# A change to a kernel

A Trainium2 kernel in raw Bass. Each change is traced through the code before it is run; then its result is given, and at the end why.

## The inputs

The reference program's inputs, by name, type and shape:

~~~text
x: float32 [128, 64, 128]
ctx_1024: float32 [128, 64, 128]
mask_1xS2_if1: int32 [1, 64]
L0_xattn_ln1_g: float32 [128]
L0_xattn_ln1_b: float32 [128]
L0_xattn_w_qkv: float32 [384, 128]
L0_xattn_w_prj1: float32 [128, 128]
L0_xattn_b_prj1: float32 [128]
L0_xattn_ln2_g: float32 [128]
L0_xattn_ln2_b: float32 [128]
L0_xattn_w_q: float32 [128, 128]
L0_xattn_w_kv: float32 [256, 128]
L0_xattn_w_prj2: float32 [128, 128]
L0_xattn_b_prj2: float32 [128]
L0_xattn_ln3_g: float32 [128]
L0_xattn_ln3_b: float32 [128]
L0_xattn_w_fc1: float32 [512, 128]
L0_xattn_b_fc1: float32 [512]
L0_xattn_w_fc2: float32 [128, 512]
L0_xattn_b_fc2: float32 [128]
L1_xattn_norm_w: float32 [128]
L1_xattn_Wq: float32 [128, 128]
L1_xattn_Wkv: float32 [256, 128]
L1_xattn_Wo: float32 [128, 128]
L2_xattn_Wqkv: float32 [128, 384]
L2_xattn_Wo1: float32 [128, 128]
L2_xattn_bo1: float32 [128]
L2_xattn_g1: float32 [128]
L2_xattn_b1: float32 [128]
L2_xattn_Wq: float32 [128, 128]
L2_xattn_Wk: float32 [128, 128]
L2_xattn_Wv: float32 [128, 128]
L2_xattn_Wo2: float32 [128, 128]
L2_xattn_bo2: float32 [128]
L2_xattn_g2: float32 [128]
L2_xattn_b2: float32 [128]
L2_xattn_W1: float32 [128, 512]
L2_xattn_bf1: float32 [512]
L2_xattn_W2: float32 [512, 128]
L2_xattn_bf2: float32 [128]
L2_xattn_g3: float32 [128]
L2_xattn_b3: float32 [128]
L3_xattn_Wqkv: float32 [128, 384]
L3_xattn_bqkv: float32 [384]
L3_xattn_Wos: float32 [128, 128]
L3_xattn_bos: float32 [128]
L3_xattn_Wq: float32 [128, 128]
L3_xattn_bq: float32 [128]
L3_xattn_Wkv: float32 [128, 256]
L3_xattn_bkv: float32 [256]
L3_xattn_Woc: float32 [128, 128]
L3_xattn_boc: float32 [128]
L3_xattn_W1: float32 [128, 512]
L3_xattn_b1: float32 [512]
L3_xattn_W2: float32 [512, 128]
L3_xattn_b2: float32 [128]
~~~

## The kernel

This version passes the check below. Parts that the changes do not touch are left out, as marked.

~~~python
from contextlib import ExitStack
import numpy as np
import concourse.bass as bass
from concourse import mybir
F32 = mybir.dt.float32
BF16 = mybir.dt.bfloat16
I32 = mybir.dt.int32
ALU = mybir.AluOpType
ACT = mybir.ActivationFunctionType
AX_X = mybir.AxisListType.X
P = 128
SEQS, LEN, DIM = 128, 64, 128
HEADS, HD = 16, 8
HID = 512
PAIRS = SEQS * LEN // P
STREAMS = 16
ROUNDS = PAIRS // STREAMS
LAYERS = 7
PER_ROUND = LAYERS * STREAMS
UNITS = PER_ROUND * ROUNDS
QUADS, SLOTS = 4, 4
HALVES = 2
HCH = HID // P
RING = 4
LAG = 1
QKV, TURN_IN, STATS = 2, 3, 4
VALUES, TURN_OUT, OUT = 2, 3, 4
MLP_TURN, UP, DOWN = 5, 6, 7
FIRST = 24
SCALE = float(HD) ** -0.5
MASKED = -1e30
MLP_H_STEP = 5
L0_SELF, L0_CROSS, L1_CROSS, L2_SELF, L2_CROSS, L3_SELF, L3_CROSS = range(LAYERS)
CROSS = {L0_CROSS, L1_CROSS, L2_CROSS, L3_CROSS}
PRE_NORM = {L0_SELF: 1e-5, L0_CROSS: 1e-5, L1_CROSS: 1e-6, L3_SELF: 1e-6, L3_CROSS: 1e-6}
POST_NORM = {L2_SELF: (0, 1e-5), L2_CROSS: (1, 1e-5)}
MLP = {L0_CROSS: 0, L2_CROSS: 1, L3_CROSS: 2}
MLP_PRE_NORM = {L0_CROSS: 1e-5, L3_CROSS: 1e-6}
MLP_POST_NORM = {L2_CROSS: (2, 1e-6)}
GELU = {L0_CROSS: ACT.Gelu, L2_CROSS: ACT.Gelu, L3_CROSS: ACT.Gelu_apprx_tanh}
MASK = {L0_SELF: 0, L2_SELF: 1, L2_CROSS: 2}
QK_BIAS = {L0_SELF: 12, L0_CROSS: 14, L3_SELF: 16, L3_CROSS: 18}
N_BIAS = 20
KV_ROW, KV_HOME = 2 * SLOTS * P, SLOTS - 1
Q_COLS, K_COLS, V_COLS = slice(0, P), slice(P, 2 * P), slice(2 * P, 3 * P)
CTX_TURN, H_TURN, ATTN_TURN, MLP_TURNED = range(4)
def stream_of(j):
    return j % STREAMS
def behind(j):
    return LAG * STREAMS * (j % 2)
def layer_of(j):
    return (j - behind(j)) % PER_ROUND // STREAMS
def round_of(j):
    return (j - behind(j)) // PER_ROUND
def in_program(n):
    return behind(n) <= n < UNITS + behind(n)
def exists(r, j):
    return not isinstance(r, int) or in_program(PER_ROUND * r + j)
def has_mlp(r, j):
    return exists(r, j) and layer_of(j) in MLP
def turns_of(n):
    return [part for part, there in ((H_TURN, in_program(n + TURN_IN)), (ATTN_TURN, in_program(n - TURN_OUT)),
                                     (MLP_TURNED, in_program(n - MLP_TURN) and layer_of(n - MLP_TURN) in MLP))
            if there]
class Norm:
    def __init__(self, sb, name, eps, steps, root):
        self.stats = sb(f"{name}_stats", [P, RING, 6])
        self.mean_var = sb(f"{name}_mean_var", [P, RING, 2])
        self.mean_sq = sb(f"{name}_mean_sq", [P, RING])
        self.var_eps = sb(f"{name}_var_eps", [P, RING])
        self.rstd = sb(f"{name}_rstd", [P, RING])
        self.normed = sb(f"{name}_normed", [P, RING, DIM])
        self.eps, self.steps, self.root = eps, steps, root
class Signal:
    def __init__(self, sem, per_layer=1, ring=1):
        self.sem = sem
        self.per_layer = [per_layer.get(layer, 0) if isinstance(per_layer, dict) else per_layer
                          for layer in range(LAYERS)]
        self.ring = ring
        self.round = STREAMS // ring * sum(self.per_layer)
        self.table = {}
    def total(self, n):
        if n not in self.table:
            self.table[n] = sum(self.per_layer[layer_of(i)] for i in range(n % self.ring, n + 1, self.ring)
                                if in_program(i))
        return self.table[n]
    def at(self, r, j, m=None):
        short = 0 if m is None else m - self.per_layer[layer_of(j)]
        if isinstance(r, int):
            return self.total(PER_ROUND * r + j) + short
        return r * self.round + (self.total(j) + short)
class PhaseSignal:
    def __init__(self, sem, happens):
        self.sem, self.happens = sem, happens
        self.table = {}
    def total(self, n):
        if n not in self.table:
            self.table[n] = sum(self.happens(i) for i in range(-STATS, n + 1))
        return self.table[n]
    def at(self, r, j):
        if isinstance(r, int):
            return self.total(PER_ROUND * r + j)
        return r * PER_ROUND + self.total(j)
def build(nc, a, out):
    ctx = ExitStack()
    with ctx:
        def sb(name, shape, dt=F32):
            return ctx.enter_context(nc.sbuf_tensor(name, shape, dt))
        def sem(name):
            return ctx.enter_context(nc.semaphore(name))
        def signal(name, per_layer=1, ring=1):
            return Signal(sem(name), per_layer, ring)
        ident = sb("ident", [P, P])
        half_ident = sb("half_ident", [P, 2, LEN], BF16)
        half_mask = sb("half_mask", [P, 2, 3, LEN], BF16)
# ... lines 116 to 151 left out
        x = sb("x", [P, STREAMS, DIM])
        x_bias = sb("x_bias", [P, STREAMS, DIM])
        ctx_t = sb("ctx_t", [P, STREAMS, P])
        qkv_rows = sb("qkv_rows", [P, RING, 3, P])
        k_slots = sb("k_slots", [P, RING, SLOTS, P])
        v_ones = sb("v_ones", [P, RING, 2, 32, HEADS // 2])
        zeros = sb("zeros", [P, KV_ROW])
        kv_dram = nc.dram_tensor("kv_dram", (RING, (P + 1) * KV_ROW), F32).ap()
        row_max = sb("row_max", [P, HEADS])
        shifted = sb("shifted", [P, 2, HALVES, 512])
        probs = sb("probs", [P, HALVES, 4, P])
# ... lines 163 to 169 left out
        rope_a = sb("rope_a", [P, 2, P])
        rope_b = sb("rope_b", [P, 2, P])
        def banks(name, n=1):
            return ctx.enter_context(nc.psum_tensor(name, [P, n, 512] if n > 1 else [P, 512], F32))
# ... lines 174 to 176 left out
        ps_wide = banks("ps_wide")
        ps_turn = banks("ps_turn")
# ... lines 179 to 182 left out
        setup_mem = sem("setup_mem")
# ... lines 184 to 186 left out
        def turns_there(n):
            return 1 if turns_of(n) else 0
# ... lines 189 to 199 left out
        turns_ready = PhaseSignal(sem("turns_ready"), turns_there)
# ... lines 201 to 205 left out
        attn_ready = signal("attn_ready")
# ... lines 207 to 211 left out
        pre_steps = signal("pre_steps", {n: 2 if n == L1_CROSS else 1 for n in PRE_NORM})
        rope_steps = signal("rope_steps", {L1_CROSS: 4})
        rope_ready = signal("rope_ready", {L1_CROSS: 1})
        twice = {n: 32 if n == L1_CROSS else 16 for n in range(LAYERS)}
        kv_written = [signal(f"kv_written{c}", twice, RING) for c in range(RING)]
        k_landed = [signal(f"k_landed{c}", 16, RING) for c in range(RING)]
        v_landed = [signal(f"v_landed{c}", 32, RING) for c in range(RING)]
        zeroed = sem("zeroed")
        rows_cleared = sem("rows_cleared")
        probs_ready = signal("probs_ready", HALVES)
        pv_copied = signal("pv_copied")
        turned_copied = PhaseSignal(sem("turned_copied"), turns_there)
        gelu_ready = signal("gelu_ready", with_mlp)
        rows_ready = signal("rows_ready", {n: 1 for n in range(LAYERS) if n != L1_CROSS})
        rope_v_ready = signal("rope_v_ready", {L1_CROSS: 1})
        post_rstd = signal("post_rstd", {n: 5 for n in POST_NORM})
        mlp_rstd = signal("mlp_rstd", {n: 3 for n in MLP_PRE_NORM})
# ... lines 229 to 233 left out
        pre_rstd = signal("pre_rstd", {n: 2 if n == L1_CROSS else 3 for n in PRE_NORM})
# ... lines 235 to 239 left out
        x_bias_ready = signal("x_bias_ready")
        mlp_x_bias_ready = signal("mlp_x_bias_ready", with_mlp)
        def k_windows(c):
            lead = KV_HOME * P
            rows = kv_dram[c, lead:lead + P * KV_ROW].rearrange("(m x) -> m x", x=SLOTS * KV_ROW)
            return rows[:, 0:SLOTS * (KV_ROW - P)].rearrange("m (s y) -> m s y", s=SLOTS)[:, :, 0:SLOTS * P]
        def kv_rows(c):
            return kv_dram[c, 0:P * KV_ROW].rearrange("(p n x) -> p n x", n=2 * SLOTS, x=P)
        x_dram = a["x"].rearrange("(r n two) t c -> r n (two t) c", two=2, n=STREAMS)
        ctx_dram = a["ctx_1024"].rearrange("(r n two) t c -> r n (two t) c", two=2, n=STREAMS)
        out_dram = out.rearrange("(r n two) t c -> r n (two t) c", two=2, n=STREAMS)
        def of_round(dram, r, s):
            if isinstance(r, int):
                return dram[r, s]
            return dram[bass.ds(r, 1), s, :, :].rearrange("r p c -> (r p) c")
        BODY = range(FIRST, FIRST + PER_ROUND)
        LAST = range(FIRST, PER_ROUND + LAG * STREAMS + DOWN + 2)
        def rounds(eng, phase):
            for j in range(-STATS, FIRST):
                phase(0, j)
            with eng.Fori(0, ROUNDS - 1) as r:
                for j in BODY:
                    phase(r, j)
            for j in LAST:
                phase(ROUNDS - 1, j)
        def pre_source(j):
            return (x_in if layer_of(j) == L0_SELF else x)[:, stream_of(j), :]
        def turned_parts(r, j):
            if isinstance(r, int):
                return turns_of(PER_ROUND * r + j)
            return [H_TURN, ATTN_TURN] + ([MLP_TURNED] if layer_of(j - MLP_TURN) in MLP else [])
        def load_count(r, j):
            return r * 16 + 16 * (round_of(j) + 1)
        def first_round(r, j):
            return isinstance(r, int) and PER_ROUND * r + j < STREAMS + behind(j)
        def attention_x(layer):
            return post_x_ready if layer in POST_NORM else residual_done
        def last_x(layer):
            if layer in MLP:
                return mlp_post_x_ready if layer in MLP_POST_NORM else mlp_residual_done
            return attention_x(layer)
        def col(name, lo=0):
            return a[name][lo:lo + P].unsqueeze(1)
        def row(name):
            return a[name].unsqueeze(0).to_broadcast([P, DIM])
        def chunks(name, n):
            return a[name].rearrange("(n p) c -> p n c", p=P) if n > 1 else a[name]
# ... lines 287 to 299 left out
        N_FIRST = len(loads)
# ... lines 301 to 329 left out
        N_LOADS = len(loads)
        def load_constants(eng, which):
            for n in range(which, N_LOADS, 3):
                done = (first_in_pool if n < N_FIRST else consts_in_pool) if which == 2 else \
                       (first_in if n < N_FIRST else consts_in)
                eng.dma_start(*loads[n]).then_inc(done, 16)
        pool_first, pool_all = len(range(2, N_FIRST, 3)), len(range(2, N_LOADS, 3))
        def wait_first_loads(eng):
            eng.wait_ge(first_in, 16 * (N_FIRST - pool_first))
            eng.wait_ge(first_in_pool, 16 * pool_first)
        def wait_other_loads(eng):
            eng.wait_ge(consts_in, 16 * (N_LOADS - N_FIRST - (pool_all - pool_first)))
            eng.wait_ge(consts_in_pool, 16 * (pool_all - pool_first))
        def by_row(cols):
            return cols.rearrange("p (g d n) -> p g n d", n=SLOTS, d=HD)
        def by_head(cols):
            return cols.rearrange("p (g n d) -> p g n d", n=SLOTS, d=HD)
        def by_parity(cols):
            return cols.rearrange("p (e d h) -> p h e d", e=2, d=HD)
        def by_pair(cols):
            return cols.rearrange("p (h e d) -> p h e d", e=2, d=HD)
        scaled_to = [(by_row(w_q[:, 0, :]), 0), (by_row(w_k[:, 0, :]), 0), (by_parity(w_v[:, 0, :]), 0),
# ... lines 352 to 356 left out
        def setup_psum(n):
            bank = ps_scores[:, n // 4, :] if n < 4 * QUADS else ps_scores_t[:, :]
            return bank[:, (n % 4) * P:(n % 4 + 1) * P]
        N_MEM = 13
        STORED_0 = 1
        with nc.Block() as block:
            @block.sync
            def _(sp):
                load_constants(sp, 0)
                def spread(r, j):
                    c = j % RING
                    rows = kv_rows(c)
                    if layer_of(j) == L1_CROSS:
                        sp.wait_ge(rope_ready.sem, rope_ready.at(r, j))
                        sp.dma_start(rows[:, KV_HOME, :], qkv_rows[:, c, 1, :]).then_inc(kv_written[c].sem, 16)
                        sp.wait_ge(rope_v_ready.sem, rope_v_ready.at(r, j))
                        sp.dma_start(rows[:, KV_HOME + SLOTS, :], qkv_rows[:, c, 2, :]).then_inc(kv_written[c].sem, 16)
                    else:
                        sp.wait_ge(rows_ready.sem, rows_ready.at(r, j))
                        sp.dma_start(rows[:, KV_HOME::SLOTS, :], qkv_rows[:, c, 1:3, :]).then_inc(kv_written[c].sem, 16)
                    sp.wait_ge(kv_written[c].sem, kv_written[c].at(r, j))
                    sp.dma_start(k_slots[:, c, :, :], k_windows(c)).then_inc(k_landed[c].sem, 16)
                    v_home = rows[:, KV_HOME + SLOTS, :].rearrange("(b k) x -> k b x", b=2)
                    for e in range(2):
                        sp.dma_start(v_ones[64 * e:64 * e + 64, c, :, HD * e:HD * e + HD, :],
                                     v_home[:, :, 64 * e:64 * e + 64]).then_inc(v_landed[c].sem, 16)
                def load_next(r, j, n):
                    s = stream_of(j)
                    sp.wait_ge(x_bias_ready.sem, x_bias_ready.at(r, j))
                    sp.dma_start(x_in[:, s, :], of_round(x_dram, n, s)).then_inc(x_loaded[s], 16)
                    sp.wait_ge(turns_ready.sem, turns_ready.at(r, j - TURN_IN))
                    sp.dma_start(ctx_in[:, s, :], of_round(ctx_dram, n, s)).then_inc(ctx_loaded[s], 16)
                def store(r, j, n):
                    s = stream_of(j)
                    sp.wait_ge(mlp_residual_done.sem, mlp_residual_done.at(r, j))
                    sp.dma_start(of_round(out_dram, n, s), x[:, s, :]).then_inc(stored[s], 16)
                sp.wait_ge(zeroed, 1)
                for c in range(RING):
                    sp.dma_start(kv_rows(c).rearrange("p n x -> p (n x)"), zeros[:, :]).then_inc(rows_cleared, 16)
                for s in [*range(0, STREAMS, 2), *range(1, STREAMS, 2)]:
                    sp.dma_start(x_in[:, s, :], x_dram[0, s]).then_inc(x_loaded[s], 16)
                    sp.dma_start(ctx_in[:, s, :], ctx_dram[0, s]).then_inc(ctx_loaded[s], 16)
                sp.wait_ge(rows_cleared, 16 * RING)
                def phase(r, j, this, following):
                    if exists(r, j + QKV):
                        spread(r, j + QKV)
                    i = j - FIRST
                    if following is not None and i >= 0 and layer_of(i) == L0_SELF and in_program(i):
                        load_next(r, i, following)
                    i = j - DOWN - 1
                    if exists(r, i) and layer_of(i) == L3_CROSS:
                        store(r, i, this)
                for j in range(-STATS, FIRST):
                    phase(0, j, 0, None)
                with sp.Fori(0, ROUNDS - 1) as r:
                    this, following = sp.snap(r + 0), sp.snap(r + 1)
                    for j in BODY:
                        phase(r, j, this, following)
                for j in LAST:
                    phase(ROUNDS - 1, j, ROUNDS - 1, None)
                for s in range(STREAMS):
                    sp.wait_ge(stored[s], 16 * ROUNDS + STORED_0)
            @block.gpsimd
            def _(pool):
                load_constants(pool, 2)
                pool.memset(zeros[:, :], 0.0).then_inc(zeroed, 1)
                pool.memset(b_o_rows[:, L1_CROSS, :], 0.0).then_inc(setup_mem, 1)
                pool.memset(biases[:, N_BIAS - len(QK_BIAS) * 2:], 0.0).then_inc(setup_mem, 1)
                pool.memset(bias_wide[:, :], 0.0).then_inc(setup_mem, 1)
# ... lines 426 to 431 left out
                def inverse_root(r, j, norm):
                    b = j % RING
                    var = norm.mean_sq[:, b:b + 1] if layer_of(j) == L1_CROSS else norm.mean_var[:, b, 1:2]
                    pool.wait_ge(norm.steps.sem, norm.steps.at(r, j))
                    pool.tensor_tensor(norm.var_eps[:, b:b + 1], var, eps[norm.eps[layer_of(j)]][:, :],
                                       ALU.add).then_inc(norm.root.sem, 1)
                    pool.wait_ge(norm.root.sem, norm.root.at(r, j, 1))
                    pool.tensor_tensor(norm.rstd[:, b:b + 1], norm.var_eps[:, b:b + 1], minus_half[:, :],
                                       ALU.pow).then_inc(norm.root.sem, 1)
                def normalised(r, j, norm, src, rms=False):
                    b = j % RING
                    if not rms:
                        pool.tensor_tensor(norm.normed[:, b, :], src, norm.mean_var[:, b, 0:1]
                                           .to_broadcast([P, DIM]), ALU.subtract).then_inc(norm.root.sem, 1)
                        src = norm.normed[:, b, :]
                    pool.wait_ge(norm.root.sem, norm.root.at(r, j, 2 if rms else 3))
                    return pool.tensor_tensor(norm.normed[:, b, :], src, norm.rstd[:, b:b + 1]
                                              .to_broadcast([P, DIM]), ALU.mult)
                def pre_norm_end(r, j):
                    layer = layer_of(j)
                    if layer in PRE_NORM:
                        inverse_root(r, j, pre_norm)
                        normalised(r, j, pre_norm, pre_source(j), rms=layer == L1_CROSS) \
                            .then_inc(h_ready.sem, 1)
                def mlp_norm_end(r, j):
                    if layer_of(j) in MLP_PRE_NORM:
                        inverse_root(r, j, mlp_norm)
                        normalised(r, j, mlp_norm, x[:, stream_of(j), :]) \
                            .then_inc(mlp_h_ready.sem, MLP_H_STEP)
                def post_norm_end(r, j, norm, g, ready):
                    s, b = stream_of(j), j % RING
                    inverse_root(r, j, norm)
                    normalised(r, j, norm, x[:, s, :]).then_inc(norm.root.sem, 1)
                    pool.wait_ge(norm.root.sem, norm.root.at(r, j, 4))
                    pool.tensor_tensor(norm.normed[:, b, :], norm.normed[:, b, :], post_g[:, g, :],
                                       ALU.mult).then_inc(norm.root.sem, 1)
                    pool.wait_ge(norm.root.sem, norm.root.at(r, j, 5))
                    pool.tensor_tensor(x[:, s, :], norm.normed[:, b, :], post_b[:, g, :],
                                       ALU.add).then_inc(ready.sem, 1)
                def attention_bias(r, j):
                    layer, s = layer_of(j), stream_of(j)
                    if layer == L0_SELF:
                        pool.wait_ge(x_loaded[s], load_count(r, j))
                        src = x_in
                        if not first_round(r, j):
# ... lines 477 to 483 left out
                def mlp_bias(r, j):
                    layer, s = layer_of(j), stream_of(j)
                    pool.wait_ge(attention_x(layer).sem, attention_x(layer).at(r, j))
                    pool.tensor_tensor(x_bias[:, s, :], x[:, s, :], b_2_rows[:, MLP[layer], :],
                                       ALU.add).then_inc(mlp_x_bias_ready.sem, 1)
                def phase(r, j):
                    out, down = j - OUT, j - DOWN
                    if exists(r, j + 1):
                        attention_bias(r, j + 1)
                    if exists(r, down) and layer_of(down) in MLP_POST_NORM:
                        post_norm_end(r, down, mlp_post_norm, MLP_POST_NORM[layer_of(down)][0], mlp_post_x_ready)
                    if exists(r, out) and layer_of(out) in POST_NORM:
                        post_norm_end(r, out, post_norm, POST_NORM[layer_of(out)][0], post_x_ready)
                    if has_mlp(r, out):
                        mlp_norm_end(r, out)
                        mlp_bias(r, out)
                    if exists(r, j + STATS):
                        pre_norm_end(r, j + STATS)
                rounds(pool, phase)
            @block.scalar
            def _(act):
                load_constants(act, 1)
                wait_other_loads(act)
                act.wait_ge(setup_mem, N_MEM)
                act.wait_ge(setup_dve, SETUP_DVE)
                def copy_turned(r, j):
                    act.wait_ge(turns_ready.sem, turns_ready.at(r, j))
                    if exists(r, j + TURN_IN) and layer_of(j + TURN_IN) == L0_SELF:
                        nc.scalar.copy(ctx_t[:, stream_of(j + TURN_IN), :], ps_turn[:, 0:P]).then_inc(ctx_turned, 1)
                    parts = turned_parts(r, j)
                    lo, hi = parts[0], parts[-1] + 1
                    nc.scalar.copy(turned[:, lo:hi, :], ps_turn[:, lo * P:hi * P]
                                   .rearrange("p (n t) -> p n t", t=P)).then_inc(turned_copied.sem, 1)
                def copy_rows(r, j):
                    act.wait_ge(qkv_ready.sem, qkv_ready.at(r, j))
                    nc.scalar.copy(qkv_rows[:, j % RING, :, :], ps_wide[:, 0:3 * P]
                                   .rearrange("p (n t) -> p n t", t=P)).then_inc(rows_ready.sem, 1)
                def copy_rope_v(r, j):
                    act.wait_ge(qkv_ready.sem, qkv_ready.at(r, j))
                    nc.scalar.copy(qkv_rows[:, j % RING, 2, :], ps_turn[:, 0:P]).then_inc(rope_v_ready.sem, 1)
                def copy_pv(r, j):
                    act.wait_ge(pv_ready.sem, pv_ready.at(r, j))
                    nc.scalar.copy(pv_sb[:, :, :], ps_out[:, 0:256].rearrange("p (u t) -> p u t", u=2)) \
                        .then_inc(pv_copied.sem, 1)
                def gelus(r, j):
                    act.wait_ge(hidden_ready.sem, hidden_ready.at(r, j))
                    nc.scalar.activation(gelu[:, :, :], ps_wide[:, :].rearrange("p (c t) -> p c t", c=HCH),
                                         GELU[layer_of(j)]).then_inc(gelu_ready.sem, 1)
                def exps(r, j, u):
                    act.wait_ge(scores_t_ready.sem, scores_t_ready.at(r, j, u + 1))
                    nc.scalar.activation(probs[:, u, :, :], ps_scores_t[:, :]
                                         .rearrange("p (h t) -> p h t", h=4), ACT.Exp,
                                         scale=SCALE).then_inc(probs_ready.sem, 1)
                def phase(r, j):
                    if exists(r, j - VALUES):
                        copy_pv(r, j - VALUES)
                    if exists(r, j - 1):
                        exps(r, j - 1, 0)
                    if exists(r, j + QKV):
                        if layer_of(j + QKV) == L1_CROSS:
                            copy_rope_v(r, j + QKV)
                        else:
                            copy_rows(r, j + QKV)
                    if exists(r, j - 1):
                        exps(r, j - 1, 1)
                    if has_mlp(r, j - UP):
                        gelus(r, j - UP)
                    if turned_parts(r, j):
                        copy_turned(r, j)
                rounds(act, phase)
            @block.tensor
            def _(pe):
# ... lines 556 to 563 left out
                ins.then_inc(setup_pe, 1)
                pe.wait_ge(setup_dve, SETUP_WIDE)
                for i, layer in enumerate((0, 5, 6)):
                    nc.tensor.matmul(ps_turn[:, i * P:(i + 1) * P], b_v_wide[:, i, :], w_o[:, layer, :],
                                     start=True, stop=True)
                ins = nc.tensor.matmul(ps_turn[:, 384:388], order[:, :], natural_b[:, :], start=True, stop=True)
                ins.then_inc(setup_pe, 1)
                pe.wait_ge(setup_dve, SETUP_BIAS)
                nc.tensor.transpose(ps_out[:, 0:P], bias_wide[:, :], ident[:, :]).then_inc(setup_pe, 1)
                pe.wait_ge(setup_dve, SETUP_DVE)
                pe.wait_ge(setup_mem, N_MEM)
                def scores(r, j):
                    layer, c = layer_of(j), j % RING
                    if layer == L1_CROSS:
                        pe.wait_ge(rope_ready.sem, rope_ready.at(r, j))
                    pe.wait_ge(k_landed[c].sem, k_landed[c].at(r, j))
                    pe.wait_ge(shifted_ready.sem, shifted_ready.at(r, j - 1))
                    for g in range(QUADS):
                        rows = slice(32 * g, 32 * g + 32)
                        for b in range(2):
                            ins = nc.tensor.matmul(ps_scores[64 * b:64 * b + 64, g, 0:256],
                                                   qkv_rows[rows, c, 0, 64 * b:64 * b + 64],
                                                   k_slots[rows, c, :, 64 * b:64 * b + 64],
                                                   start=True, stop=layer not in MASK)
                    if layer in MASK:
                        for half in range(2):
                            for g in range(QUADS):
                                rows = slice(32 * g, 32 * g + 32)
                                for b in range(2):
                                    ins = nc.tensor.matmul(ps_scores[64 * b:64 * b + 64, g, 0:256],
                                                           half_ident[rows, half, :],
                                                           half_mask[rows, half, MASK[layer], :].unsqueeze(1)
                                                           .to_broadcast([32, SLOTS, LEN]),
                                                           start=False, stop=half == 1)
                    ins.then_inc(scores_ready.sem, 1)
                def values(r, j):
                    c = j % RING
                    pe.wait_ge(v_landed[c].sem, v_landed[c].at(r, j))
                    pe.wait_ge(attn_ready.sem, attn_ready.at(r, j - 1))
                    pe.wait_ge(probs_ready.sem, probs_ready.at(r, j))
                    for u in range(HALVES):
                        for b in range(2):
                            for h in range(4):
                                ins = nc.tensor.matmul(ps_out[32 * h:32 * h + 32,
                                                              u * P + 64 * b:u * P + 64 * b + 64],
                                                       v_ones[:, c, b, :, 4 * u + h],
                                                       probs[:, u, h, 64 * b:64 * b + 64], start=True, stop=True)
                    ins.then_inc(pv_ready.sem, 1)
                def transposes(r, j, u):
                    pe.wait_ge(shifted_ready.sem, shifted_ready.at(r, j, u + 1))
                    if u:
                        pe.wait_ge(probs_ready.sem, probs_ready.at(r, j, 1))
                    for h in range(4):
                        ins = nc.tensor.transpose(ps_scores_t[:, h * P:(h + 1) * P],
                                                  shifted[:, j % 2, u, h * P:(h + 1) * P], ident[:, :])
                    ins.then_inc(scores_t_ready.sem, 1)
                def turned_free(r, j):
                    pe.wait_ge(turned_copied.sem, turned_copied.at(r, j - 1))
                def wide_read(r, j):
                    if exists(r, j):
                        if layer_of(j) == L1_CROSS:
                            pe.wait_ge(rope_steps.sem, rope_steps.at(r, j))
                        else:
                            pe.wait_ge(rows_ready.sem, rows_ready.at(r, j))
                def qkv(r, j):
                    layer = layer_of(j)
# ... lines 630 to 649 left out
                def residuals_read(r, j):
                    pe.wait_ge(residual_done.sem, residual_done.at(r, j - OUT))
                    pe.wait_ge(mlp_residual_done.sem, mlp_residual_done.at(r, j - DOWN))
                def mlp_down(r, j):
                    pe.wait_ge(gelu_ready.sem, gelu_ready.at(r, j))
                    for c in range(HCH):
                        ins = nc.tensor.matmul(ps_turn[:, 256:384], gelu[:, c, :], w_2[:, MLP[layer_of(j)], c, :],
                                               start=c == 0, stop=c == HCH - 1)
                    ins.then_inc(mlp_y_ready.sem, 1)
                def project(r, j):
                    nc.tensor.matmul(ps_turn[:, P:2 * P], turned[:, ATTN_TURN, :], w_o[:, layer_of(j), :],
                                     start=True, stop=True).then_inc(y_ready.sem, 1)
                def pv_t(r, j):
                    pe.wait_ge(pv_copied.sem, pv_copied.at(r, j))
                    for u in range(HALVES):
                        ins = nc.tensor.transpose(ps_out[:, 256 + u * P:256 + (u + 1) * P], pv_sb[:, u, :],
                                                  ident[:, :])
                    ins.then_inc(pv_t_ready.sem, 1)
# ... lines 668 to 677 left out
                def turns(r, j):
# ... lines 679 to 681 left out
                    if has_mlp(r, j - MLP_TURN):
                        unit = j - MLP_TURN
                        layer = layer_of(unit)
                        if layer in MLP_PRE_NORM:
                            pe.wait_ge(mlp_h_ready.sem, mlp_h_ready.at(r, unit))
                            src = mlp_norm.normed[:, unit % RING, :]
                        else:
                            pe.wait_ge(attention_x(layer).sem, attention_x(layer).at(r, unit))
                            src = x[:, stream_of(unit), :]
                        ins = nc.tensor.transpose(ps_turn[:, 384:512], src, ident[:, :])
                    if exists(r, j + TURN_IN):
                        unit = j + TURN_IN
                        layer, s = layer_of(unit), stream_of(unit)
                        if layer in PRE_NORM:
                            pe.wait_ge(h_ready.sem, h_ready.at(r, unit))
                            src = pre_norm.normed[:, unit % RING, :]
                        else:
                            if layer_of(unit - STREAMS) in POST_NORM:
                                pe.wait_ge(post_x_ready.sem, post_x_ready.at(r, unit - STREAMS))
                            src = x[:, s, :]
                        if layer == L0_SELF:
                            pe.wait_ge(ctx_loaded[s], load_count(r, unit))
                            nc.tensor.transpose(ps_turn[:, 0:P], ctx_in[:, s, :], ident[:, :])
                        ins = nc.tensor.transpose(ps_turn[:, P:2 * P], src, ident[:, :])
                    if exists(r, j - TURN_OUT):
                        ins = nc.tensor.transpose(ps_turn[:, 256:384], attn[:, (j - TURN_OUT) % 2, :], ident[:, :])
                    ins.then_inc(turns_ready.sem, 1)
                def phase(r, j):
                    if exists(r, j):
                        scores(r, j)
                    if exists(r, j - VALUES):
                        values(r, j - VALUES)
                    if exists(r, j - 1):
                        transposes(r, j - 1, 0)
                    turned_free(r, j)
                    if not turned_parts(r, j - 1):
                        residuals_read(r, j - 1)
                    if has_mlp(r, j - DOWN):
                        mlp_down(r, j - DOWN)
                    if exists(r, j - OUT):
                        project(r, j - OUT)
                    if exists(r, j + QKV):
                        qkv(r, j + QKV)
                    if exists(r, j - VALUES):
                        pv_t(r, j - VALUES)
                    if exists(r, j - 1):
                        transposes(r, j - 1, 1)
                    if has_mlp(r, j - UP):
                        mlp_up(r, j - UP)
                    if turned_parts(r, j):
                        turns(r, j)
                rounds(pe, phase)
            @block.vector
            def _(dve):
                v = nc.vector
                for rows, one, zero in ((slice(0, 64), 16, 24), (slice(64, 128), 24, 16)):
                    v.memset(v_ones[rows, :, :, one:one + HD, :], 1.0).then_inc(setup_mem, 1)
                    v.memset(v_ones[rows, :, :, zero:zero + HD, :], 0.0).then_inc(setup_mem, 1)
                    v.memset(v_ones[rows, :, :, 24 - one:32 - one, :], 0.0).then_inc(setup_mem, 1)
                wait_first_loads(dve)
                for s in range(STREAMS):
                    v.memset(x[:, s, 0:1], 0.0).then_inc(stored[s], STORED_0)
                done = [0]
                def step(ins):
                    done[0] += 1
                    ins.then_inc(setup_dve, 1)
                def settle():
                    dve.wait_ge(setup_dve, done[0])
                dve.wait_ge(setup_pe, 1)
                def like(dst, src):
                    if len(dst.shape) == 2:
                        return src
                    return by_pair(src) if dst.shape[2] == 2 else by_head(src)
# ... lines 755 to 842 left out
                def mlp_norm_begin(r, j):
                    if layer_of(j) in MLP_PRE_NORM:
                        dve.wait_ge(residual_done.sem, residual_done.at(r, j))
                        dve.wait_ge(mlp_h_ready.sem, mlp_h_ready.at(r, j - RING))
                        norm_begin(r, j, mlp_norm, x[:, stream_of(j), :])
# ... lines 848 to 851 left out
                    def two(t):
                        return t.rearrange("p (b t) -> p b t", b=2)
# ... lines 854 to 857 left out
                                        ALU.mult).then_inc(rope_steps.sem, 1)
                def rope_sum(r, j):
                    dve.wait_ge(rope_steps.sem, rope_steps.at(r, j))
                    v.tensor_tensor(qkv_rows[:, j % RING, 0:2, :], rope_a[:, :, :], rope_b[:, :, :],
                                    ALU.add).then_inc(rope_ready.sem, 1)
                def maxima(r, j):
                    dve.wait_ge(scores_ready.sem, scores_ready.at(r, j))
                    v.tensor_reduce(row_max[:, :].rearrange("p (g n) -> p g n", n=SLOTS),
                                    ps_scores[:, :, 0:256].rearrange("p g (n k) -> p g n k", k=LEN),
                                    AX_X, ALU.max).then_inc(max_done.sem, 1)
                def shift(r, j, u):
                    dve.wait_ge(max_done.sem, max_done.at(r, j))
                    v.tensor_tensor(shifted[:, j % 2, u, :].rearrange("p (g n k) -> p g n k", n=SLOTS, k=LEN),
                                    ps_scores[:, 2 * u:2 * u + 2, 0:256].rearrange("p g (n k) -> p g n k", k=LEN),
                                    row_max[:, 8 * u:8 * u + 8].rearrange("p (g n) -> p g n", n=SLOTS).unsqueeze(3)
                                    .to_broadcast([P, 2, SLOTS, LEN]), ALU.subtract).then_inc(shifted_ready.sem, 1)
                def normalise(r, j):
                    dve.wait_ge(pv_t_ready.sem, pv_t_ready.at(r, j))
                    view = ps_out[:, 256:512].rearrange("p (h w e d) -> p h w e d", w=2, e=2, d=HD)
                    v.reciprocal(recip[:, :].rearrange("p (h e) -> p h e", e=2),
                                 view[:, :, 1, :, 0]).then_inc(recip_done.sem, 1)
                    dve.wait_ge(recip_done.sem, recip_done.at(r, j))
                    v.tensor_tensor(attn[:, j % 2, :].rearrange("p (h e d) -> p h e d", e=2, d=HD), view[:, :, 0, :, :],
                                    recip[:, :].rearrange("p (h e) -> p h e", e=2).unsqueeze(3)
                                    .to_broadcast([P, HEADS // 2, 2, HD]), ALU.mult).then_inc(attn_ready.sem, 1)
                def residual(r, j):
                    layer, s = layer_of(j), stream_of(j)
# ... lines 885 to 905 left out
                def phase(r, j):
                    rope = exists(r, j + QKV) and layer_of(j + QKV) == L1_CROSS
                    if exists(r, j):
                        maxima(r, j)
                        shift(r, j, 0)
                    if has_mlp(r, j - DOWN):
                        mlp_residual(r, j - DOWN)
                    if exists(r, j - OUT):
                        residual(r, j - OUT)
                    if rope:
                        rope_products(r, j + QKV)
                    if exists(r, j):
                        shift(r, j, 1)
                    if exists(r, j - VALUES):
                        normalise(r, j - VALUES)
                    if rope:
                        rope_sum(r, j + QKV)
                    if has_mlp(r, j - OUT):
                        mlp_norm_begin(r, j - OUT)
                    if exists(r, j + STATS):
                        pre_norm_begin(r, j + STATS)
                rounds(dve, phase)
SETUP_RAW_T = 8
SETUP_WIDE = SETUP_RAW_T + 9 + 11 + 4 + 3
SETUP_BIAS = SETUP_WIDE + 4 + 12 + 10 + 1 + 11 + 1 + 3
SETUP_DVE = SETUP_BIAS + 3 + 7
# ... lines 932 to 934 left out
    half = HD // 2
# ... lines 936 to 946 left out
def kernel(**inputs):
# ... lines 948 to 951 left out
    for name, value in {**inputs, **constants()}.items():
        value = np.ascontiguousarray(value)
        arrays[f"in_{name}"] = value
        aps[name] = nc.dram_tensor(f"in_{name}", value.shape, mybir.dt.from_np(value.dtype),
                                   kind="ExternalInput").ap()
    out = nc.dram_tensor("out_0", (SEQS, LEN, DIM), F32, kind="ExternalOutput").ap()
# ... lines 958 to 961 left out
~~~

## The check

Each version is built for the chip and then run in the instruction-level simulator with its race detector on. The run must end, and the outputs must be finite and agree with the reference within bounds. A version can fail by a data race, a semaphore race, a deadlock, NaN or inf, wrong values, a read of memory that it has not written, or a refusal by the build. The simulator fills memory that was never written with NaN and refuses most reads of bytes that still belong to an earlier tile.

## Change 1, to the kernel above

~~~diff
--- before.py
+++ after.py
@@ -22,8 +22,10 @@
 HALVES = 2
 HCH = HID // P
 RING = 4
+FAR = 8
+V_COLUMNS = 4 * HD
 LAG = 1
-QKV, TURN_IN, STATS = 2, 3, 4
+QKV, TURN_IN, STATS = 3, 4, 5
 VALUES, TURN_OUT, OUT = 2, 3, 4
 MLP_TURN, UP, DOWN = 5, 6, 7
 FIRST = 24
@@ -41,7 +43,7 @@
 MASK = {L0_SELF: 0, L2_SELF: 1, L2_CROSS: 2}
 QK_BIAS = {L0_SELF: 12, L0_CROSS: 14, L3_SELF: 16, L3_CROSS: 18}
 N_BIAS = 20
-KV_ROW, KV_HOME = 2 * SLOTS * P, SLOTS - 1
+K_ROW, K_HOME = SLOTS * P, (SLOTS - 1) * P
 Q_COLS, K_COLS, V_COLS = slice(0, P), slice(P, 2 * P), slice(2 * P, 3 * P)
 CTX_TURN, H_TURN, ATTN_TURN, MLP_TURNED = range(4)
 def stream_of(j):
@@ -152,11 +154,12 @@
         x = sb("x", [P, STREAMS, DIM])
         x_bias = sb("x_bias", [P, STREAMS, DIM])
         ctx_t = sb("ctx_t", [P, STREAMS, P])
-        qkv_rows = sb("qkv_rows", [P, RING, 3, P])
+        qk_rows = sb("qk_rows", [P, RING, 2, P])
+        v_rows = sb("v_rows", [P, FAR, 2, HEADS // 2, V_COLUMNS])
         k_slots = sb("k_slots", [P, RING, SLOTS, P])
-        v_ones = sb("v_ones", [P, RING, 2, 32, HEADS // 2])
-        zeros = sb("zeros", [P, KV_ROW])
-        kv_dram = nc.dram_tensor("kv_dram", (RING, (P + 1) * KV_ROW), F32).ap()
+        v_ones = sb("v_ones", [P, FAR, 2, HEADS // 2, V_COLUMNS])
+        zeros = sb("zeros", [P, K_ROW])
+        k_dram = nc.dram_tensor("k_dram", (RING, (P + 1) * K_ROW), F32).ap()
         row_max = sb("row_max", [P, HEADS])
         shifted = sb("shifted", [P, 2, HALVES, 512])
         probs = sb("probs", [P, HALVES, 4, P])
@@ -212,17 +215,16 @@
         pre_steps = signal("pre_steps", {n: 2 if n == L1_CROSS else 1 for n in PRE_NORM})
         rope_steps = signal("rope_steps", {L1_CROSS: 4})
         rope_ready = signal("rope_ready", {L1_CROSS: 1})
-        twice = {n: 32 if n == L1_CROSS else 16 for n in range(LAYERS)}
-        kv_written = [signal(f"kv_written{c}", twice, RING) for c in range(RING)]
+        k_written = [signal(f"k_written{c}", 16, RING) for c in range(RING)]
         k_landed = [signal(f"k_landed{c}", 16, RING) for c in range(RING)]
-        v_landed = [signal(f"v_landed{c}", 32, RING) for c in range(RING)]
+        v_landed = [signal(f"v_landed{c}", 64, FAR) for c in range(FAR)]
         zeroed = sem("zeroed")
         rows_cleared = sem("rows_cleared")
         probs_ready = signal("probs_ready", HALVES)
         pv_copied = signal("pv_copied")
         turned_copied = PhaseSignal(sem("turned_copied"), turns_there)
         gelu_ready = signal("gelu_ready", with_mlp)
-        rows_ready = signal("rows_ready", {n: 1 for n in range(LAYERS) if n != L1_CROSS})
+        rows_ready = signal("rows_ready", {n: 2 for n in range(LAYERS) if n != L1_CROSS})
         rope_v_ready = signal("rope_v_ready", {L1_CROSS: 1})
         post_rstd = signal("post_rstd", {n: 5 for n in POST_NORM})
         mlp_rstd = signal("mlp_rstd", {n: 3 for n in MLP_PRE_NORM})
@@ -240,11 +242,15 @@
         x_bias_ready = signal("x_bias_ready")
         mlp_x_bias_ready = signal("mlp_x_bias_ready", with_mlp)
         def k_windows(c):
-            lead = KV_HOME * P
-            rows = kv_dram[c, lead:lead + P * KV_ROW].rearrange("(m x) -> m x", x=SLOTS * KV_ROW)
-            return rows[:, 0:SLOTS * (KV_ROW - P)].rearrange("m (s y) -> m s y", s=SLOTS)[:, :, 0:SLOTS * P]
-        def kv_rows(c):
-            return kv_dram[c, 0:P * KV_ROW].rearrange("(p n x) -> p n x", n=2 * SLOTS, x=P)
+            rows = k_dram[c, K_HOME:K_HOME + P * K_ROW]
+            return bass.AP(tensor=rows.tensor, offset=rows.offset,
+                           ap=[[SLOTS * K_ROW, P // SLOTS], [K_ROW - P, SLOTS], [1, SLOTS * P]])
+        def k_rows(c):
+            return k_dram[c, 0:P * K_ROW].rearrange("(p x) -> p x", x=K_ROW)
+        def v_pairs(f):
+            wide = v_rows[:, f, :, :, :]
+            step = wide.ap[1][0] + HD
+            return bass.AP(tensor=wide.tensor, offset=wide.offset, ap=[wide.ap[0], [step, 2], wide.ap[2], [1, HD]])
         x_dram = a["x"].rearrange("(r n two) t c -> r n (two t) c", two=2, n=STREAMS)
         ctx_dram = a["ctx_1024"].rearrange("(r n two) t c -> r n (two t) c", two=2, n=STREAMS)
         out_dram = out.rearrange("(r n two) t c -> r n (two t) c", two=2, n=STREAMS)
@@ -345,7 +351,7 @@
         def by_head(cols):
             return cols.rearrange("p (g n d) -> p g n d", n=SLOTS, d=HD)
         def by_parity(cols):
-            return cols.rearrange("p (e d h) -> p h e d", e=2, d=HD)
+            return cols.rearrange("p (e h d) -> p h e d", e=2, d=HD)
         def by_pair(cols):
             return cols.rearrange("p (h e d) -> p h e d", e=2, d=HD)
         scaled_to = [(by_row(w_q[:, 0, :]), 0), (by_row(w_k[:, 0, :]), 0), (by_parity(w_v[:, 0, :]), 0),
@@ -363,23 +369,26 @@
             @block.sync
             def _(sp):
                 load_constants(sp, 0)
+                def rows_out(r, j):
+                    c, f = j % RING, j % FAR
+                    rope = layer_of(j) == L1_CROSS
+                    if rope:
+                        sp.wait_ge(rope_ready.sem, rope_ready.at(r, j))
+                    else:
+                        sp.wait_ge(rows_ready.sem, rows_ready.at(r, j, 1))
+                    sp.dma_start(k_rows(c)[:, K_HOME:], qk_rows[:, c, 1, :]).then_inc(k_written[c].sem, 16)
+                    if rope:
+                        sp.wait_ge(rope_v_ready.sem, rope_v_ready.at(r, j))
+                    else:
+                        sp.wait_ge(rows_ready.sem, rows_ready.at(r, j))
+                    for e in range(2):
+                        for b in range(2):
+                            sp.dma_start(v_ones[64 * e:64 * e + 64, f, b, :, :], v_rows[64 * b:64 * b + 64, f, e, :, :]) \
+                                .then_inc(v_landed[f].sem, 16)
                 def spread(r, j):
                     c = j % RING
-                    rows = kv_rows(c)
-                    if layer_of(j) == L1_CROSS:
-                        sp.wait_ge(rope_ready.sem, rope_ready.at(r, j))
-                        sp.dma_start(rows[:, KV_HOME, :], qkv_rows[:, c, 1, :]).then_inc(kv_written[c].sem, 16)
-                        sp.wait_ge(rope_v_ready.sem, rope_v_ready.at(r, j))
-                        sp.dma_start(rows[:, KV_HOME + SLOTS, :], qkv_rows[:, c, 2, :]).then_inc(kv_written[c].sem, 16)
-                    else:
-                        sp.wait_ge(rows_ready.sem, rows_ready.at(r, j))
-                        sp.dma_start(rows[:, KV_HOME::SLOTS, :], qkv_rows[:, c, 1:3, :]).then_inc(kv_written[c].sem, 16)
-                    sp.wait_ge(kv_written[c].sem, kv_written[c].at(r, j))
+                    sp.wait_ge(k_written[c].sem, k_written[c].at(r, j))
                     sp.dma_start(k_slots[:, c, :, :], k_windows(c)).then_inc(k_landed[c].sem, 16)
-                    v_home = rows[:, KV_HOME + SLOTS, :].rearrange("(b k) x -> k b x", b=2)
-                    for e in range(2):
-                        sp.dma_start(v_ones[64 * e:64 * e + 64, c, :, HD * e:HD * e + HD, :],
-                                     v_home[:, :, 64 * e:64 * e + 64]).then_inc(v_landed[c].sem, 16)
                 def load_next(r, j, n):
                     s = stream_of(j)
                     sp.wait_ge(x_bias_ready.sem, x_bias_ready.at(r, j))
@@ -392,14 +401,16 @@
                     sp.dma_start(of_round(out_dram, n, s), x[:, s, :]).then_inc(stored[s], 16)
                 sp.wait_ge(zeroed, 1)
                 for c in range(RING):
-                    sp.dma_start(kv_rows(c).rearrange("p n x -> p (n x)"), zeros[:, :]).then_inc(rows_cleared, 16)
+                    sp.dma_start(k_rows(c), zeros[:, :]).then_inc(rows_cleared, 16)
                 for s in [*range(0, STREAMS, 2), *range(1, STREAMS, 2)]:
                     sp.dma_start(x_in[:, s, :], x_dram[0, s]).then_inc(x_loaded[s], 16)
                     sp.dma_start(ctx_in[:, s, :], ctx_dram[0, s]).then_inc(ctx_loaded[s], 16)
                 sp.wait_ge(rows_cleared, 16 * RING)
                 def phase(r, j, this, following):
+                    if exists(r, j + QKV - 1):
+                        spread(r, j + QKV - 1)
                     if exists(r, j + QKV):
-                        spread(r, j + QKV)
+                        rows_out(r, j + QKV)
                     i = j - FIRST
                     if following is not None and i >= 0 and layer_of(i) == L0_SELF and in_program(i):
                         load_next(r, i, following)
@@ -516,11 +527,14 @@
                                    .rearrange("p (n t) -> p n t", t=P)).then_inc(turned_copied.sem, 1)
                 def copy_rows(r, j):
                     act.wait_ge(qkv_ready.sem, qkv_ready.at(r, j))
-                    nc.scalar.copy(qkv_rows[:, j % RING, :, :], ps_wide[:, 0:3 * P]
-                                   .rearrange("p (n t) -> p n t", t=P)).then_inc(rows_ready.sem, 1)
+                    nc.scalar.copy(qk_rows[:, j % RING, :, :], ps_wide[:, 0:2 * P].rearrange("p (n t) -> p n t", t=P)) \
+                        .then_inc(rows_ready.sem, 1)
+                    nc.scalar.copy(v_pairs(j % FAR), ps_wide[:, V_COLS].rearrange("p (e h d) -> p e h d", e=2, d=HD)) \
+                        .then_inc(rows_ready.sem, 1)
                 def copy_rope_v(r, j):
                     act.wait_ge(qkv_ready.sem, qkv_ready.at(r, j))
-                    nc.scalar.copy(qkv_rows[:, j % RING, 2, :], ps_turn[:, 0:P]).then_inc(rope_v_ready.sem, 1)
+                    nc.scalar.copy(v_pairs(j % FAR), ps_turn[:, 0:P].rearrange("p (e h d) -> p e h d", e=2, d=HD)) \
+                        .then_inc(rope_v_ready.sem, 1)
                 def copy_pv(r, j):
                     act.wait_ge(pv_ready.sem, pv_ready.at(r, j))
                     nc.scalar.copy(pv_sb[:, :, :], ps_out[:, 0:256].rearrange("p (u t) -> p u t", u=2)) \
@@ -579,26 +593,26 @@
                     pe.wait_ge(k_landed[c].sem, k_landed[c].at(r, j))
                     pe.wait_ge(shifted_ready.sem, shifted_ready.at(r, j - 1))
                     for g in range(QUADS):
-                        rows = slice(32 * g, 32 * g + 32)
+                        of_g = slice(32 * g, 32 * g + 32)
                         for b in range(2):
                             ins = nc.tensor.matmul(ps_scores[64 * b:64 * b + 64, g, 0:256],
-                                                   qkv_rows[rows, c, 0, 64 * b:64 * b + 64],
-                                                   k_slots[rows, c, :, 64 * b:64 * b + 64],
+                                                   qk_rows[of_g, c, 0, 64 * b:64 * b + 64],
+                                                   k_slots[of_g, c, :, 64 * b:64 * b + 64],
                                                    start=True, stop=layer not in MASK)
                     if layer in MASK:
                         for half in range(2):
                             for g in range(QUADS):
-                                rows = slice(32 * g, 32 * g + 32)
+                                of_g = slice(32 * g, 32 * g + 32)
                                 for b in range(2):
                                     ins = nc.tensor.matmul(ps_scores[64 * b:64 * b + 64, g, 0:256],
-                                                           half_ident[rows, half, :],
-                                                           half_mask[rows, half, MASK[layer], :].unsqueeze(1)
+                                                           half_ident[of_g, half, :],
+                                                           half_mask[of_g, half, MASK[layer], :].unsqueeze(1)
                                                            .to_broadcast([32, SLOTS, LEN]),
                                                            start=False, stop=half == 1)
                     ins.then_inc(scores_ready.sem, 1)
                 def values(r, j):
-                    c = j % RING
-                    pe.wait_ge(v_landed[c].sem, v_landed[c].at(r, j))
+                    f = j % FAR
+                    pe.wait_ge(v_landed[f].sem, v_landed[f].at(r, j))
                     pe.wait_ge(attn_ready.sem, attn_ready.at(r, j - 1))
                     pe.wait_ge(probs_ready.sem, probs_ready.at(r, j))
                     for u in range(HALVES):
@@ -606,7 +620,7 @@
                             for h in range(4):
                                 ins = nc.tensor.matmul(ps_out[32 * h:32 * h + 32,
                                                               u * P + 64 * b:u * P + 64 * b + 64],
-                                                       v_ones[:, c, b, :, 4 * u + h],
+                                                       v_ones[:, f, b, 4 * u + h, :],
                                                        probs[:, u, h, 64 * b:64 * b + 64], start=True, stop=True)
                     ins.then_inc(pv_ready.sem, 1)
                 def transposes(r, j, u):
@@ -734,10 +748,9 @@
             @block.vector
             def _(dve):
                 v = nc.vector
-                for rows, one, zero in ((slice(0, 64), 16, 24), (slice(64, 128), 24, 16)):
-                    v.memset(v_ones[rows, :, :, one:one + HD, :], 1.0).then_inc(setup_mem, 1)
-                    v.memset(v_ones[rows, :, :, zero:zero + HD, :], 0.0).then_inc(setup_mem, 1)
-                    v.memset(v_ones[rows, :, :, 24 - one:32 - one, :], 0.0).then_inc(setup_mem, 1)
+                for e in range(2):
+                    for at, value in ((HD - HD * e, 0.0), (2 * HD + HD * e, 1.0), (3 * HD - HD * e, 0.0)):
+                        v.memset(v_rows[:, :, e, :, at:at + HD], value).then_inc(setup_mem, 1)
                 wait_first_loads(dve)
                 for s in range(STREAMS):
                     v.memset(x[:, s, 0:1], 0.0).then_inc(stored[s], STORED_0)
@@ -858,7 +871,7 @@
                                         ALU.mult).then_inc(rope_steps.sem, 1)
                 def rope_sum(r, j):
                     dve.wait_ge(rope_steps.sem, rope_steps.at(r, j))
-                    v.tensor_tensor(qkv_rows[:, j % RING, 0:2, :], rope_a[:, :, :], rope_b[:, :, :],
+                    v.tensor_tensor(qk_rows[:, j % RING, :, :], rope_a[:, :, :], rope_b[:, :, :],
                                     ALU.add).then_inc(rope_ready.sem, 1)
                 def maxima(r, j):
                     dve.wait_ge(scores_ready.sem, scores_ready.at(r, j))
~~~

### Trace

1. Hunks in order.
 - Constants: `FAR = 8`, `V_COLUMNS = 32`; `QKV, TURN_IN, STATS` go from 2, 3, 4 to 3, 4, 5; `K_ROW = 512`, `K_HOME = 384`.
 - Buffers: `qk_rows` (ring 4), `v_rows` and `v_ones` (ring 8), smaller `zeros`, `k_dram`.
 - Signals: `k_written` 16, `v_landed` 64 over 8 semaphores, `rows_ready` 2.
 - Access patterns: `k_windows`, `k_rows`, `v_pairs`; `by_parity` order becomes (e h d).
 - SP: `rows_out` for j+3, `spread` for j+2; clearing through `k_rows`.
 - ACT: two copies per unit; rope V through `v_pairs`.
 - PE: `scores` renames; `values` reads `v_ones[:, f, b, 4 * u + h, :]`.
 - DVE: memsets of `v_rows`; `rope_sum` writes `qk_rows`.

2. Is `k_windows` the same window in smaller rows? Partition p=4m+s starts at 384 + 2048m + 384s = 512p + 384 - 128s. Row p's K is at 512p+384, so it lands at element 128s, slot s. For s=0 the window ends at 512(p+1)+384, just before the next K. For p=127, s=3 the end is 65536, inside the cleared 128 rows. The other elements are zeros, cleared before `sp.wait_ge(rows_cleared, 16 * RING)`.

3. Does `v_pairs` stay inside its slot? The slice has steps 256, 32, 1; the pattern is [264,2],[32,8],[1,8]. The largest offset is 264+224+7=495, below 512. e=0 fills columns 0-7, e=1 fills 8-15. The memsets give e=0 zeros at 8, ones at 16, zeros at 24; e=1 gives zeros at 0, ones at 24, zeros at 16. All 32 columns have a writer.

4. Are those memsets ordered before the DMAs? There are six increments of `setup_mem`, as in the removed loop, so `N_MEM = 13` holds. ACT waits for it before any copy, and SP waits on `rows_ready` or `rope_v_ready` from ACT. The order is carried through.

5. Is V still multiplied in the same layout? The DMA puts token 64b+k of parity e on partition 64e+k, in block b. Four DMAs add 64, the total that `values` awaits. `by_parity(w_v...)` and both copies agree on (e h d). The 32 stationary columns remain value-even, value-odd, ones-even, ones-odd, as `normalise` expects. Its destination still has dimension 2 equal to 2, so `like` takes `by_pair`.

6. Is `qk_rows` reused too early? Unit j+3 uses slot (j-1)%4. In PE phase j, `scores(r, j)` precedes `qkv(r, j + QKV)`, so `scores` of j-1 has been issued earlier. The Trainium skill says matmuls start and complete in program order. ACT writes after `qkv_ready`, and DVE after `rope_in_ready`. SP's read of j-1's K row is finished through `k_written`, then `k_landed`, which `scores` of j-1 awaited. The same chain frees `k_dram` and `k_slots`.

7. Is ring 8 enough for V? Unit j+3 shares with j-5, whose `values` runs at PE phase j-3. That wait on `v_landed` covers the DMA reads of `v_rows`, and its matmuls precede the new `qkv`. Per round `v_landed[f]` gains 14·64=896 = 2·448, and 112 is a multiple of 8. The skill requires the full increment, and the full 64 is awaited.

8. Can SP and PE wait on each other? Unit n is copied at ACT phase n-3, sent at SP phase n-3, spread at n-2, scored at n. The stores and loads SP meets between concern units about 11 and 27 back. `rows_ready.at(r, j, 1)` is total minus one, met by the first ACT copy. No cycle appears.

9. Do the mixed parities upset `turns`? With `TURN_IN` even and `TURN_OUT` odd, at n=451 the parts are H (455 exists) and MLP (446), without attention (448 does not exist). The copy takes 128:512, including a finite old middle part. At phase 452 `project(448)` does not exist, so that part is unread. Lines 679-681 are left out; the needed bank ordering there cannot be checked.

10. Does the in-loop `PhaseSignal` still meet its waits? Phases -3, -1 and 1 have no turns. For `load_next` with r=1, i=0 the wait is 112+total(-4)=113, where the true total at 108 is 110. Count 113 comes at phase 111, while SP is at phase 136. It is over-strong but met.

11. Does `STATS = 5` over `RING = 4` break `pre_norm`? In steady state DVE phase n-5 has passed `maxima(n-5)`, which follows PE turns at n-6; unit n-4 was turned at n-8. At the start, unit 4 reuses slot 0 at phase -1. No `maxima` has run, while unit 0 is read from `normed` in `turns(-4)`. The printed `inverse_root` and `normalised` wait only on steps and root. Before the change unit 4 came in phase 0, after `maxima(0)`. The remaining edge would have to be in `pre_norm_begin`, left out, so this neither closes nor becomes a proven race. Units 6 and 8 are covered by `maxima(0)` and `maxima(2)`.

12. Space and operands: the four buffers grow by -2048+16384+8192-2048 = 20480 bytes per partition; the full total cannot be formed. ACT reads PSUM and writes SBUF in fp32, and DMA touches only SBUF and DRAM, which the skill allows.

13. Weighing: every printed new access closes. The riskiest new access is the `v_pairs` write into a recycled slot, closed by `pe.wait_ge(v_landed[f].sem, v_landed[f].at(r, j))` eight units earlier. The doubt left is a startup data race on `pre_norm.normed` slot 0 at unit 4, resting on unseen waits. The forecast is a narrow pass, with that race the likeliest alternative.

Verdict before the run: it passes the check (chance of passing: 56 in 100).

### Result

The version failed with a data race.

~~~text
RaceCondition: Single-core race (core 0)
WRITE(pre_normed) without proper synchronization with prior op READ(pre_normed) which is PE instruction #35, but this WRITE is only synchronized with PE instructions through #33.
Prior Instruction I-11108 :  PE Matmult out=[dt.float32@ps_turn_set+128:[[512, 128], [1, 128]]] in=[dt.float32@ident_set:[[128, 128], [1, 128]], dt.float32@pre_normed_set:[[512, 128], [1, 128]]] start_tensor_calc=True stop_tensor_calc=True is_transpose=True tile_size=(128, 128) tile_position=(0, 0)  update:S[turns_ready]++1
Current Instruction I-3043 :  PL TensorTensor out=[dt.float32@pre_normed_set:[[512, 128], [1, 128]]] in=[dt.float32@x_in_set+512:[[2048, 128], [1, 128]], dt.float32@pre_mean_var_set:[[8, 128], [0, 128]]] op=AluOpType.subtract  update:S[pre_rstd]++1
~~~

## Trying a fix

Step 11 found this: the WRITE is unit 4's ALU.subtract into slot 0 of pre_normed; the READ, PE #35, is unit 0's transpose in turns(-4), covered only through #33. STATS = 5 exposed it. Pool's pre_norm_end must await that read's turns_ready before either write form.

~~~diff
--- before.py
+++ after.py
@@ -462,4 +462,5 @@
                     layer = layer_of(j)
                     if layer in PRE_NORM:
+                        pool.wait_ge(turns_ready.sem, turns_ready.at(r, j - RING - TURN_IN))
                         inverse_root(r, j, pre_norm)
                         normalised(r, j, pre_norm, pre_source(j), rms=layer == L1_CROSS) \
~~~

Unit 4 now waits for count 1, which turns(-4) raises after reading unit 0. Pool phase p waits on turns(p-3), whose printed inputs from Pool come from earlier Pool phases, so no cycle appears. Loop counts are exact: total(21) is 23 and total(133) is 135. A second fault in the left-out pre_norm_begin or bank waits could have been hidden by this one; that is the main risk, and a pass is likelier. Chance of passing: 82 in 100.

The patched version failed with a data race.

~~~text
RaceCondition: Single-core race (core 0)
READ(attn) without proper synchronization with prior op WRITE(attn) which is DVE instruction #125, but this READ is only synchronized with DVE instructions through #123.
Prior Instruction I-27975 : DVE TensorTensor wait:S[recip_done]>=1 out=[dt.float32@attn_set:[[256, 128], [1, 128]]] in=[dt.float32@ps_out_set+256:[[512, 128], [32, 8], [1, 16]], dt.float32@recip_set:[[16, 128], [1, 16], [0, 8]]] op=AluOpType.mult  update:S[attn_ready]++1
Current Instruction I-11478 :  PE Matmult wait:S[mlp_residual_done]>=0 out=[dt.float32@ps_turn_set+256:[[512, 128], [1, 128]]] in=[dt.float32@ident_set:[[128, 128], [1, 128]], dt.float32@attn_set:[[256, 128], [1, 128]]] start_tensor_calc=True stop_tensor_calc=True is_transpose=True tile_size=(128, 128) tile_position=(0, 0)  update:S[turns_ready]++1
~~~

### A second try, on top of the first

The pre_normed race is gone; a second fault it hid now shows. At PE phase 3, turns transposes unit 0's attn, while DVE's normalise(0) writes it. The printed wait is in values: values(1) would await attn_ready of unit 0, but in_program(1) is false, and values(0) awaits only earlier units. Before the change phase 3 also turned unit 6, whose pre_norm_begin came in DVE phase 2 after normalise(0); its h_ready likely carried the order. TURN_IN = 4 moves unit 6 to phase 2, so phase 3 has attention alone. The repair must order each read after its unit's attn_ready, independent of neighbours. At the transpose it covers every parity, phase 466 included, where values(464) is absent. The turned, probs and ps_out reuses keep waits of their own.

~~~diff
--- before.py
+++ after.py
@@ -720,4 +720,5 @@
                         ins = nc.tensor.transpose(ps_turn[:, P:2 * P], src, ident[:, :])
                     if exists(r, j - TURN_OUT):
+                        pe.wait_ge(attn_ready.sem, attn_ready.at(r, j - TURN_OUT))
                         ins = nc.tensor.transpose(ps_turn[:, 256:384], attn[:, (j - TURN_OUT) % 2, :], ident[:, :])
                     ins.then_inc(turns_ready.sem, 1)
~~~

At phase 3 the wait is for count 1, raised by normalise(0) in DVE phase 2 from PE's pv_t of phase 2, so it cannot close a cycle. In the loop total(21) is 14 and total(133) is 126, exactly one round of 112 apart. No buffer or increment changes. The risk is another order once carried by the old phase parity in a left-out helper, such as the bank waits of mlp_up or qkv; a pass remains likelier. Chance of passing: 77 in 100.

The patched version passed the check.

The last run confirms that both waits together pass; the patched version was not run on a chip. The first try's run tested its wait alone, which removed the `pre_normed` report; the `attn` wait ran only beside it. Both cure missing order. Once the pipeline is full, the `maxima` chain and the wait in `values` already give that order, so nothing of the change is given up. The unit 6 explanation guesses at a left-out line, `pre_norm_begin`.

## Why change 1 failed

Bytes that another engine reads may be rewritten only after a wait that the read itself precedes. For `pre_norm.normed` the steady state gets this from DVE: `maxima` waits on `scores_ready`, which follows the earlier turn in PE order, before DVE's statistics release Pool. With `STATS` = 4 that already held at the first reuse.

The second fault is the opposite order: a read needs a wait for the write of its own unit. The wait in `values` belongs to the next unit, and where that unit does not exist the wait is absent too.

A chip is exposed too (not run): the Trainium skill's architecture page says engines run in parallel and unsynchronised access to the same memory is a real hazard. A late PE would transpose unit 4's rows as unit 0's.

The trace in hindsight. Step 11 reached the exact place, then said "this neither closes nor becomes a proven race", and step 13 forecast a pass on the chance that an unseen wait in `pre_norm_begin` might hold.

The printed code leaned the other way. The sibling `mlp_norm_begin` waits on `mlp_h_ready.at(r, j - RING)`, which Pool itself increments. That frees the statistics slot and says nothing of PE's read. `inverse_root` and `normalised` wait on no PE semaphore either.

The windows in step 2 and the space in step 12 recount correctly, and step 11's cover for units 6 and 8 holds.

Step 13's "every printed new access closes" was too wide. Step 9 looked at the mixed parities, but only at which parts are copied and read. No step asked which wait orders PE's read of `attn` in a phase where neither `values` nor the `h_ready` wait runs. The first try's run showed that gap as a second race.

To carry over. When a pipeline lead such as `STATS` or `TURN_IN` changes, run the first use and the first reuse of each slot through the prologue. A wait that the steady state gets from another stage or a neighbouring unit is missing in phases where that stage or unit does not exist.
